# A change to a kernel

A Trainium2 kernel in raw Bass. Each change is traced through the code before it is run; then its result is given, and at the end why.

## The inputs

From the reference program:

~~~python
kernel_name = 'mk_prb_d2_jaxref_r8_18e831'
~~~

The reference program's inputs, by name, type and shape:

~~~text
L0_attn_x: float32 [4, 1024, 128]
L0_attn_Wq: float32 [128, 128]
L0_attn_bq: float32 [128]
L0_attn_Wk: float32 [128, 128]
L0_attn_bk: float32 [128]
L0_attn_Wv: float32 [128, 128]
L0_attn_bv: float32 [128]
L0_attn_Wo: float32 [128, 128]
L0_attn_bo: float32 [128]
L0_ffn_weight: float32 [128, 128]
L0_ffn_bias: float32 [128]
L1_attn_Wq: float32 [128, 1024]
L1_attn_Wk: float32 [128, 1024]
L1_attn_Wv: float32 [128, 1024]
L1_attn_Wf: float32 [128, 1024]
L1_attn_Wb: float32 [128, 16]
L1_attn_A_log: float32 [16]
L1_attn_dt_bias: float32 [1024]
L1_attn_Wg: float32 [128, 1024]
L1_attn_bg: float32 [1024]
L1_attn_Wo: float32 [1024, 128]
L1_attn_norm_w: float32 [64]
L1_ffn_Wqkv: float32 [6, 128, 3072]
L1_ffn_q_scale: float32 [6, 64]
L1_ffn_k_scale: float32 [6, 64]
L1_ffn_Wo: float32 [6, 1024, 128]
L1_ffn_ln_g: float32 [6, 128]
L1_ffn_ln_b: float32 [6, 128]
L1_ffn_W1: float32 [6, 128, 682]
L1_ffn_b1: float32 [6, 682]
L1_ffn_W2: float32 [6, 341, 128]
L1_ffn_b2: float32 [6, 128]
~~~

## The kernel

This version passes the check below. Parts that the changes do not touch are left out, as marked.

~~~python
from contextlib import ExitStack
import concourse.bass as bass
from concourse import mybir
F32 = mybir.dt.float32
BF16 = mybir.dt.bfloat16
I32 = mybir.dt.int32
ALU = mybir.AluOpType
ACT = mybir.ActivationFunctionType
AX_X = mybir.AxisListType.X
P = 128
B, T, C = 4, 1024, 128
NT = T // P
HEADS = 16
# ... lines 14 to 21 left out
D1 = 64
INNER = HEADS * D1
NCH = INNER // P
# ... lines 25 to 27 left out
WINDOW = 32
KEYS = WINDOW + P
# ... lines 30 to 32 left out
FTOK = 512
MASKED = -1e30
class Chain:
# ... lines 36 to 38 left out
    def mark(self, ins):
        self.n += 1
        ins.then_inc(self.sem, 1)
        return self.n
    def after(self, n=None):
        self.eng.wait_ge(self.sem, self.n if n is None else n)
    def do(self, ins):
        self.mark(ins)
# ... lines 47 to 59 stand in the diff
    with ExitStack() as ctx:
        sem = lambda n: ctx.enter_context(nc.semaphore(n))
        loaded, ident_zero, ident_set, zeroed = sem("ld_x"), sem("ld_id0"), sem("ld_id"), sem("ld_zero")
        block = ctx.enter_context(nc.Block())
        ident, identb, X, XA, XB = keep["ident"], keep["identb"], keep["X"], keep["XA"], keep["XB"]
        @block.sync
        def _(sp):
# ... lines 67 to 71 left out
        def _(pool):
# ... lines 73 to 80 left out
        def _(dve):
# ... lines 82 to 84 left out
def quantize(pool, ch, u, scale, out, a, g):
# ... lines 86 to 88 left out
    ch.do(pool.tensor_tensor(g, g, a, ALU.add))
    ch.do(pool.tensor_scalar(g, g, 8.0, None, ALU.add))
    ch.do(pool.tensor_tensor(u, u, g, ALU.mult))
    ch.do(pool.tensor_scalar(a, u, ROUND, -ROUND, ALU.add, ALU.add))
# ... lines 93 to 95 left out
    ch.do(pool.tensor_scalar(u, g, -14.0, None, ALU.add))
    ch.do(pool.tensor_tensor(u, u, g, ALU.mult))
    ch.do(pool.tensor_scalar(u, u, 56.0, 1.0 / 64.0, ALU.add, ALU.mult))
# ... lines 99 to 109 left out
def wide(mx):
    return mx.unsqueeze(2).broadcast_to([P, C // 32, 32])
def l0_phase(nc, io, keep):
    ident, identb, X, XA = keep["ident"], keep["identb"], keep["X"], keep["XA"]
    with ExitStack() as ctx:
        sem = lambda n: ctx.enter_context(nc.semaphore(n))
        sb = lambda n, s, d=F32: ctx.enter_context(nc.sbuf_tensor(n, s, d))
        ps = lambda n, s, d=F32: ctx.enter_context(nc.psum_tensor(n, s, d))
# ... lines 118 to 148 left out
        PT = sb("PT0", [P, 2, NT, P])
# ... lines 150 to 175 left out
        def _(sp):
            for dst, src in ((wqkv, "wqkv0"), (wo, "woT0"), (wraw, "w_ffn0"), (cos, "cos0"), (sin, "sin0")):
                sp.dma_start(dst[:], io[src]).then_inc(s["w_in"], 16)
# ... lines 179 to 184 left out
        def _(pool):
# ... lines 186 to 194 left out
            with rounds(pool) as b:
                with pool.Fori(0, NT) as i:
# ... lines 197 to 199 left out
                    pool.sem_inc(s["passed"], 1)
# ... lines 201 to 204 left out
                    pool.sem_inc(s["passed"], 1)
                    hh = lambda t, a: t[:, a * C:a * C + C].rearrange("p (h d) -> p h d", h=HEADS)
                    qd = Qtok[:, bass.ds(i, 1), :, :].rearrange("p a h d -> p (a h) d")
                    def put(t, k, src, a, m):
                        dst = t[:, :, a * D0:(a + m) * D0]
                        sr = hh(src, k)
                        if m > 1:
                            dst = dst.rearrange("p h (m d) -> p h m d", m=m)
# ... lines 213 to 225 left out
                pool.sem_inc(s["passed"], 1)
                with pool.Fori(0, NT) as i:
# ... lines 228 to 230 left out
                    pool.sem_inc(s["passed"], 1)
        @block.scalar
        def _(act):
            act.wait_ge(s["w_turned"], 1)
            act.activation(wdT[:], pX, ACT.Copy).then_inc(s["w_kept"], 1)
            with rounds(act) as b:
                with act.Fori(0, NT) as i:
                    n = b * NT + i
                    act.wait_ge(s["xn_turned"], n + 1)
                    act.activation(xnT[:], pX, ACT.Copy).then_inc(s["xn_kept"], 1)
                    act.wait_ge(s["k_turned"], n + 1)
                    act.activation(kT[:, :, bass.ds(i * P, P)], pTb[:], ACT.Copy).then_inc(s["k_kept"], 1)
                with act.Fori(0, NT) as i:
                    n = b * NT + i
                    act.wait_ge(s["q_turned"], n + 1)
                    act.activation(qTm[:], pTb[:], ACT.Copy).then_inc(s["q_kept"], 1)
                    act.wait_ge(s["qe_turned"], n + 1)
                    act.activation(qTe[:], pTb[:], ACT.Copy).then_inc(s["qe_kept"], 1)
                    for h in range(HEADS):
                        act.wait_ge(s["e_ready"], n * HEADS + h + 1)
                        if h >= 2:
                            act.wait_ge(s["o_ready"], n * HEADS + h - 1)
# ... lines 253 to 255 left out
                    act.activation(attT[:], pX, ACT.Copy).then_inc(s["out_kept"], 1)
                    act.activation(xdT[:], pX2, ACT.Copy).then_inc(s["out_kept"], 1)
                    act.wait_ge(s["xn2_turned"], n + 1)
                    act.activation(XA[:, bass.ds(b, 1), bass.ds(1 + i * P, P)].rearrange("p a t -> p (a t)"),
                                   pX, ACT.Copy).then_inc(s["xn2_kept"], 1)
        @block.tensor
        def _(pe):
# ... lines 263 to 266 left out
            with rounds(pe) as b:
                with pe.Fori(0, NT) as i:
# ... lines 269 to 277 left out
                    mm.then_inc(s["k_turned"], 1)
                    pe.wait_ge(s["k_kept"], n + 1)
                with pe.Fori(0, NT) as i:
                    n = b * NT + i
                    def turn_q(done, turned):
                        pe.wait_ge(s[done], n + 1)
# ... lines 284 to 299 left out
                    def values(h):
                        pe.wait_ge(s["exp_done"], n * HEADS + h + 1)
                        for j in range(NT):
                            mm = pe.matmul(oh[:, h, 0:D0 + 1], PT[:, h % 2, j, :], Vaug[:, j, h, :],
                                           start=(j == 0), stop=(j == NT - 1))
                        mm.then_inc(s["o_ready"], 1)
# ... lines 306 to 331 left out
        def _(dve):
# ... lines 333 to 339 left out
            with rounds(dve) as b:
                with dve.Fori(0, NT) as i:
                    n = b * NT + i
                    ch = Chain(dve, s["v_chain"])
                    ins = normalize(dve, ch, one(X, n), xn[:])
                    ins.then_inc(s["xn_ready"], 1)
# ... lines 346 to 351 left out
                    sn = nsin[:, bass.ds(i, 1), :].broadcast_to([P, 2 * HEADS, D0 // 2])
# ... lines 353 to 368 left out
                with dve.Fori(0, NT) as i:
# ... lines 370 to 380 left out
                    dve.wait_ge(s["q_turned"], n + 1)
# ... lines 382 to 387 left out
                    dve.wait_ge(s["o_ready"], n * HEADS + HEADS)
# ... lines 389 to 399 left out
def l1_attn_phase(nc, io, keep):
    ident, X, XA = keep["ident"], keep["X"], keep["XA"]
    with ExitStack() as ctx:
        sem = lambda n: ctx.enter_context(nc.semaphore(n))
        sb = lambda n, s, d=F32: ctx.enter_context(nc.sbuf_tensor(n, s, d))
        ps = lambda n, s, d=F32: ctx.enter_context(nc.psum_tensor(n, s, d))
# ... lines 406 to 412 left out
        dist, before = sb("dist", [P, P]), sb("before", [P, P])
# ... lines 414 to 422 left out
        sqa, sqb = sb("sqa1", [P, INNER]), sb("sqb1", [P, INNER])
        bt, bv = sb("bt1", [P, HEADS]), sb("bv1", [P, HEADS])
        ss, rr, tn = sb("ss1", [P, 2 * HEADS]), sb("rr1", [P, 2 * HEADS]), sb("tn1", [P, 2 * HEADS])
        qT, kT, qdT = sb("qT1", [P, NCH, P]), sb("kT1", [P, NCH, P]), sb("qdT1", [P, NCH, P])
# ... lines 427 to 434 left out
        heads = lambda t: t.rearrange("p (h d) -> p h d", d=D1)
# ... lines 436 to 447 left out
        def _(sp):
            load = lambda dst, src: sp.dma_start(dst, src).then_inc(s["w_in"], 16)
# ... lines 450 to 467 left out
        def _(pool):
            pool.wait_ge(s["w_in"], W_IN)
            with pool.Fori(0, B * NT) as n:
                ch = Chain(pool, s["p_chain"])
                pool.wait_ge(s["k_kept"], n + 1)
                pool.sem_inc(s["passed"], 1)
                pool.tensor_tensor(heads(kp[:]), heads(ks[:]), wide(kdec[:]), ALU.mult).then_inc(s["kp_ready"], 1)
                pool.wait_ge(s["f_kept"], n + 1)
                pool.sem_inc(s["passed"], 1)
                pool.wait_ge(s["r_ready"], n + 1)
                pool.sem_inc(s["passed"], 1)
# ... lines 479 to 481 left out
                pool.sem_inc(s["passed"], 1)
# ... lines 483 to 485 left out
        def _(act):
# ... lines 487 to 497 left out
            with act.Fori(0, B) as b:
                with act.Fori(0, NT) as i:
                    n = b * NT + i
                    act.activation(xT[:], XA[:, bass.ds(b, 1), bass.ds(1 + i * P, P)].rearrange("p a t -> p (a t)"),
                                   ACT.Copy).then_inc(s["x_kept"], 1)
                    for src, dst, r, k in ((PA, qs, "q_ready", "q_kept"), (PB, ks, "k_ready", "k_kept"),
                                           (PC, vs, "v_ready", "v_kept")):
                        act.wait_ge(s[r], n + 1)
                        act.activation(dst[:], flat(src), ACT.Silu).then_inc(s[k], 1)
                    act.wait_ge(s["k_kept"], n + 1)
                    act.activation(sqa[:], qs[:], ACT.Square).then_inc(s["sqq"], 1)
                    act.activation(sqb[:], ks[:], ACT.Square).then_inc(s["sqk"], 1)
                    act.wait_ge(s["b_ready"], n + 1)
                    act.activation(bt[:], PD[:, 0, 0:HEADS], ACT.Sigmoid).then_inc(s["b_kept"], 1)
                    for src, dst, r, k in ((PA, fs, "f_ready", "f_kept"), (PB, gs, "g_ready", "g_kept")):
                        act.wait_ge(s[r], n + 1)
                        act.activation(dst[:], flat(src), ACT.Sigmoid).then_inc(s[k], 1)
                    act.wait_ge(s["q_turned"], n + 1)
                    act.activation(qT[:], tiles(PC), ACT.Copy).then_inc(s["qT_kept"], 1)
                    act.wait_ge(s["k_turned"], n + 1)
                    act.activation(kT[:], tiles(PD), ACT.Copy).then_inc(s["kT_kept"], 1)
                    act.wait_ge(s["o1_ready"], n + 1)
                    act.activation(sqa[:], o1[:], ACT.Square).then_inc(s["sqo"], 1)
                    act.wait_ge(s["o_turned"], n + 1)
                    act.activation(oT[:], tiles(PC), ACT.Copy).then_inc(s["oT_kept"], 1)
                    act.wait_ge(s["y_kept"], n + 1)
        @block.tensor
        def _(pe):
# ... lines 526 to 528 left out
            with pe.Fori(0, B * NT) as n:
                def project(dst, k, bias, done):
                    for a in range(2):
                        r = slice(a * 512, a * 512 + 512)
                        mm = pe.matmul(dst[:, a, :], xT[:], W5[:, k, r], start=True, stop=(bias is None))
                        if bias is not None:
                            mm = pe.matmul(dst[:, a, :], ones[:], brow[:, bias, r], start=False, stop=True)
                    mm.then_inc(s[done], 1)
                def turn(dst, src, done):
                    for c in range(NCH):
                        mm = pe.transpose(tiles(dst)[:, c, :], src[:, c * P:c * P + P], ident[:])
                    mm.then_inc(s[done], 1)
# ... lines 541 to 549 left out
                pe.wait_ge(s["v_kept"], n + 1)
# ... lines 551 to 553 left out
                pe.wait_ge(s["qT_kept"], n + 1)
                pe.wait_ge(s["kT_kept"], n + 1)
# ... lines 556 to 574 left out
                mm.then_inc(s["o_ready"], 1)
# ... lines 576 to 583 left out
                pe.wait_ge(s["oT_kept"], n + 1)
# ... lines 585 to 589 left out
        def _(dve):
# ... lines 591 to 601 left out
            with dve.Fori(0, B) as b:
                dve.memset(St[:], 0.0).then_inc(s["st_zeroed"], 1)
                dve.wait_ge(s["st_zeroed"], b + 1)
                dve.sem_inc(s["passed"], 1)
                with dve.Fori(0, NT) as i:
                    n = b * NT + i
                    ch = Chain(dve, s["v_chain"])
                    dve.wait_ge(s["sqq"], n + 1)
                    ch.mark(dve.tensor_reduce(ss[:, 0:HEADS], heads(sqa[:]), AX_X, ALU.add))
                    dve.wait_ge(s["sqk"], n + 1)
                    ch.do(dve.tensor_reduce(ss[:, HEADS:2 * HEADS], heads(sqb[:]), AX_X, ALU.add))
                    ch.do(dve.tensor_scalar(ss[:], ss[:], L2_TINY, None, ALU.max))
                    rsqrt(dve, ch, rr[:], ss[:], tn[:])
                    dve.wait_ge(s["b_kept"], n + 1)
                    dve.tensor_tensor(bv[:], bt[:], rr[:, HEADS:2 * HEADS], ALU.mult).then_inc(s["r_ready"], 1)
                    dve.wait_ge(s["r_ready"], n + 1)
                    dve.wait_ge(s["v_kept"], n + 1)
                    dve.tensor_tensor(heads(vp[:]), heads(vs[:]), wide(bv[:]), ALU.mult).then_inc(s["vp_ready"], 1)
                    dve.wait_ge(s["q_turned"], n + 1)
                    dve.wait_ge(s["qT_kept"], n + 1)
# ... lines 622 to 627 left out
                    dve.wait_ge(s["o_ready"], n + 1)
                    dve.wait_ge(s["gq_ready"], n + 1)
                    dve.tensor_tensor(feat4(o1[:]), o_feat, feat4(fs[:]), ALU.mult).then_inc(s["o1_ready"], 1)
                    ch.do(dve.tensor_tensor(StA[:], St[:], A128[:].unsqueeze(2).broadcast_to([P, NCH, D1]), ALU.mult))
                    dve.wait_ge(s["st_ready"], n + 1)
                    ch.mark(dve.tensor_tensor(St[0:D1], StA[0:D1], tiles(PB)[0:D1, :, 0:D1], ALU.add))
                    dve.tensor_tensor(St[D1:P], StA[D1:P], tiles(PB)[D1:P, :, D1:P], ALU.add).then_inc(s["st_kept"], 1)
                    dve.wait_ge(s["sqo"], n + 1)
                    ch.do(dve.tensor_reduce(ss[:, 0:HEADS], heads(sqa[:]), AX_X, ALU.add))
                    ch.do(dve.tensor_scalar(ss[:, 0:HEADS], ss[:, 0:HEADS], 1.0 / D1, RMS_EPS, ALU.mult, ALU.add))
                    rsqrt(dve, ch, bv[:], ss[:, 0:HEADS], tn[:, 0:HEADS])
                    ch.do(dve.tensor_tensor(heads(o1[:]), heads(o1[:]), wide(bv[:]), ALU.mult))
# ... lines 640 to 642 left out
                    dve.tensor_tensor(one(X, n), PD[:, 0, 0:C], one(X, n), ALU.add).then_inc(s["y_kept"], 1)
                    dve.wait_ge(s["st_kept"], n + 1)
                    ch.close()
def l1_ffn_phase(nc, io, keep):
    ident, identb, XA, XB = keep["ident"], keep["identb"], keep["XA"], keep["XB"]
    with ExitStack() as ctx:
        sem = lambda n: ctx.enter_context(nc.semaphore(n))
        sb = lambda n, s, d=F32: ctx.enter_context(nc.sbuf_tensor(n, s, d))
        ps = lambda n, s, d=F32: ctx.enter_context(nc.psum_tensor(n, s, d))
        Wqkv = sb("Wqkv", [P, 3 * INNER])
        Wo = sb("Wo", [P, NCH, C])
        qsc, ksc = sb("qsc", [P, D1]), sb("ksc", [P, D1])
        rot = {k: sb(k, [P, NT, D1]) for k in ("cos_q", "sin_q", "cos_k", "sin_k")}
        tab = {k: sb("t_" + k, [P, NT, D1]) for k in rot}
        mask = sb("mask", [P, NT, 2 * KEYS], BF16)
        stays = sb("stays", [P, NT])
        W1 = sb("W1", [P, 2 * FFN])
        W2 = sb("W2", [P, 3, C])
        lng, lnb, b2 = sb("lng", [P, 1]), sb("lnb", [P, 1]), sb("b2", [P, 1])
# ... lines 662 to 675 stand in the diff
        on, oT = sb("on", [P, INNER]), sb("oT", [P, NCH, P])
        xf = sb("xf", [P, FTOK])
        st, mv = sb("st", [P, 4, 6]), sb("mv", [P, 4, 2])
        ve, rs, tv = sb("ve", [P, 4]), sb("rs", [P, 4]), sb("tv", [P, 4])
        xn, xnT = sb("xn", [P, 4, P]), sb("xnT", [P, FTOK])
        G, H = sb("G", [P, 3, FTOK]), sb("H", [P, 3, FTOK])
        PS, PO, PR = ps("PS", [P, 2, 512]), ps("PO", [P, 2, 512]), ps("PR", [P, 2, 512])
        PT1, PM = ps("PT1", [P, 512]), ps("PM", [P, 512])
        flat = lambda t: t[:].rearrange("p a k -> p (a k)")
        tiles = lambda t: t[:].rearrange("p a (c t) -> p (a c) t", t=P)
        heads = lambda t: t.rearrange("p (h d) -> p h d", d=D1)
        halves = lambda t: t.rearrange("p (h a j) -> p h a j", a=2, j=D1 // 2)
        wide = lambda t: t.unsqueeze(2).broadcast_to([P, HEADS, D1])
        yA = PM[:, P:2 * P]
        turned_p = PT1[:].rearrange("p (h t) -> p h t", t=P)
        turned_l = PM[0:WINDOW, 0:4 * WINDOW].rearrange("p (h t) -> p h t", t=WINDOW)
        fbank = [PS[:, 0, :], PS[:, 1, :], PO[:, 0, :], PO[:, 1, :], PR[:, 0, :], PR[:, 1, :]]
# ... lines 693 to 699 stand in the diff
        s = {n: sem("f_" + n) for n in names}
        AW, FW = 16 * 4, 16 * 13
        TILES, BLOCKS = B * NT, B * T // FTOK
        block = ctx.enter_context(nc.Block())
        @block.sync
        def _(sp):
            for k in rot:
                sp.dma_start(rot[k][:], io[k]).then_inc(s["consts"], 16)
            sp.dma_start(mask[:], io["mask"]).then_inc(s["consts"], 16)
            sp.dma_start(stays[:], io["stays"]).then_inc(s["consts"], 16)
            def at(name, l):
                a = io["L1_ffn_" + name]
                a = a[bass.ds(l, 1)]
                return a.rearrange("a m n -> (a m) n") if len(a.shape) == 3 else a
            def attn_weights(l):
                load = lambda dst, src: sp.dma_start(dst, src).then_inc(s["aw_in"], 16)
                load(Wqkv[:], at("Wqkv", l))
                load(Wo[:], at("Wo", l).rearrange("(c p) n -> p c n", p=P))
                load(qsc[:], at("q_scale", l).broadcast_to([P, D1]))
                load(ksc[:], at("k_scale", l).broadcast_to([P, D1]))
            def ffn_weights(l):
                load = lambda dst, src: sp.dma_start(dst, src).then_inc(s["fw_in"], 16)
# ... lines 722 to 734 left out
            with sp.Fori(0, DEPTH - 1) as l:
                sp.wait_ge(s["xb_kept"], (l + 1) * TILES)
# ... lines 737 to 740 left out
        def _(pool):
            pool.memset(kT[:], 0.0).then_inc(s["first"], 1)
            pool.memset(VL[:], 0.0).then_inc(s["first"], 1)
            pool.wait_ge(s["first"], 2)
            def shifted(dst, src, b, i, m, done, n):
                h = C // 2
                for k, (r, first) in enumerate(((slice(0, h), 1), (slice(h, C), 0))):
                    pool.tensor_copy(dst[r, :], src[r, bass.ds(b, 1), bass.ds(first + i * m, m)]
                                     .rearrange("p a t -> p (a t)")).then_inc(s[done], 1)
                    pool.wait_ge(s[done], 2 * n + k + 1)
                    pool.sem_inc(s["passed"], 1)
            with pool.Fori(0, DEPTH) as l:
                pool.wait_ge(s["xa_kept"], l * BLOCKS + 1)
                pool.sem_inc(s["passed"], 1)
# ... lines 755 to 766 stand in the diff
                    pool.sem_inc(s["passed"], 1)
                pool.wait_ge(s["xb_kept"], (l + 1) * TILES)
                pool.sem_inc(s["passed"], 1)
                with pool.Fori(0, B) as b:
                    with pool.Fori(0, T // FTOK) as i:
                        m = l * BLOCKS + b * (T // FTOK) + i
                        shifted(xf, XB, b, i, FTOK, "xf_ready", m)
                        pool.wait_ge(s["xf_turned"], m + 1)
                        pool.sem_inc(s["passed"], 1)
        @block.scalar
        def _(act):
            act.wait_ge(s["first"], 2)
            act.wait_ge(s["consts"], 16 * 6)
# ... lines 780 to 798 stand in the diff
                        act.wait_ge(s["p_turned"], 4 * n + g - 1)
                    for j in range(4):
                        h = 4 * g + j
                        ins = act.activation(Pr[:, g % 2, j, :], PS[:, j % 2, (j // 2) * KEYS:(j // 2 + 1) * KEYS],
# ... lines 803 to 840 stand in the diff
                with act.Fori(0, BLOCKS) as t:
                    m = l * BLOCKS + t
                    act.wait_ge(s["fw_in"], (l + 1) * FW)
                    act.wait_ge(s["xn_turned"], m + 1)
                    act.activation(xnT[:], fturn2, ACT.Identity, bias=lnb[:, 0:1], scale=lng[:, 0:1])\
                       .then_inc(s["xnT_kept"], 1)
                    for k, (f, w) in enumerate(FCH):
# ... lines 848 to 852 left out
        def _(pe):
            pe.wait_ge(s["consts"], 16 * 6)
            pe.wait_ge(s["first"], 2)
            with pe.Fori(0, DEPTH) as l:
                pe.wait_ge(s["aw_in"], (l + 1) * AW)
                pe.sem_inc(s["passed"], 1)
                def project(a, k, done, free):
                    for h in range(2):
                        if free:
                            pe.wait_ge(s[free[0]], 2 * free[1] + h + 1)
                        f = k * INNER + h * 512
                        pe.matmul(PR[:, h, :], xs[:], Wqkv[:, f:f + 512], start=True, stop=True)\
                            .then_inc(s[done], 1)
                def turn(src, done, free):
                    for h in range(2):
                        pe.wait_ge(s[free[0]], 2 * free[1] + h + 1)
                        for c in range(4 * h, 4 * h + 4):
                            mm = pe.transpose(PR[:, h, (c % 4) * P:(c % 4) * P + P], src[:, c * P:c * P + P], ident[:])
                        mm.then_inc(s[done], 1)
                def scores(n, i, g):
                    for a in range(2):
                        r = slice(a * D1, a * D1 + D1)
                        pe.matmul(PS[:, a, 0:2 * KEYS], identb[:],
                                  mask[:, bass.ds(i, 1), :].rearrange("p a k -> p (a k)"), start=True, stop=False)
                        for k in range(2):
                            c = 2 * g + k
                            mm = pe.matmul(PS[:, a, k * KEYS:k * KEYS + KEYS], qT[r, c, :], kT[r, c, :],
                                           start=False, stop=(k == 1))
                    mm.then_inc(s["s_ready"], 1)
                def turn_p(n, g):
                    for j in range(4):
                        pe.transpose(turned_p[:, j, :], Pr[:, g % 2, j, WINDOW:KEYS], ident[:])
                    for j in range(4):
# ... lines 886 to 959 stand in the diff
                pe.sem_inc(s["passed"], 1)
                with pe.Fori(0, BLOCKS) as t:
                    m = l * BLOCKS + t
                    pe.wait_ge(s["xf_ready"], 2 * m + 2)
                    for c in range(4):
                        mm = pe.transpose(fturn[:, c * P:c * P + P], xf[:, c * P:c * P + P], ident[:])
# ... lines 966 to 982 left out
        def _(dve):
            dve.wait_ge(s["consts"], 16 * 6)
            dve.sem_inc(s["xa_kept"], 1)
            with dve.Fori(0, DEPTH) as l:
                dve.wait_ge(s["aw_in"], (l + 1) * AW)
                dve.sem_inc(s["passed"], 1)
                ch = Chain(dve, s["v_chain"])
                for k, sc in (("q", qsc), ("k", ksc)):
                    ch.mark(dve.tensor_tensor(tab["cos_" + k][:], rot["cos_" + k][:],
                                              sc[:].unsqueeze(1).broadcast_to([P, NT, D1]), ALU.mult))
                    for a in range(2):
                        r, o = slice(a * hh, a * hh + hh), slice((1 - a) * hh, (1 - a) * hh + hh)
# ... lines 995 to 1018 stand in the diff
                        .then_inc(s["kr_ready"], 1)
                def keep_scales(ch):
                    ch.do(dve.tensor_scalar(rq8[:], rr[:, 0:HEADS], QK_SCALE, None, ALU.mult))
                def maxima(n, g, ch):
                    dve.wait_ge(s["s_ready"], 4 * n + g + 1)
                    q = slice(4 * g, 4 * g + 4)
                    ch.do(dve.tensor_reduce(mx[:, q].rearrange("p (c a) -> p a c", a=2),
                                            PS[:, :, 0:2 * KEYS].rearrange("p a (c j) -> p a c j", j=KEYS),
                                            AX_X, ALU.max))
                    dve.scalar_tensor_tensor(out=nb[:, q], in0=mx[:, q], scalar=-1.0, in1=rq8[:, q],
                                             op0=ALU.mult, op1=ALU.mult).then_inc(s["nb_ready"], 1)
                def keep_p(n, g, ch):
                    dve.wait_ge(s["p_turned"], 4 * n + g + 1)
                    ch.mark(dve.tensor_copy(PL[:, g % 2], turned_l))
                    ch.after()
                    dve.tensor_copy(PT[:, g % 2], turned_p).then_inc(s["p_kept"], 1)
                def output(n, t):
                    dve.wait_ge(s["y_ready"], n + 1)
                    here = lambda x: x[:, bass.ds(t // NT, 1), bass.ds(1 + (t % NT) * P, P)].rearrange("p a t -> p (a t)")
                    dve.tensor_tensor(here(XB), yA, here(XA), ALU.add).then_inc(s["xb_kept"], 1)
                def tile(n, t, ahead, behind):
                    ch = Chain(dve, s["v_chain"])
# ... lines 1041 to 1061 stand in the diff
                    ch.do(dve.reciprocal(rden[:], den[:]))
                    dve.wait_ge(s["o_ready"], n + 1)
# ... lines 1064 to 1077 stand in the diff
                output(last, TILES - 1)
                dve.wait_ge(s["fw_in"], (l + 1) * FW)
                dve.sem_inc(s["passed"], 1)
                with dve.Fori(0, B) as b:
                    with dve.Fori(0, T // FTOK) as i:
                        m = l * BLOCKS + b * (T // FTOK) + i
                        ch = Chain(dve, s["f_chain"])
# ... lines 1085 to 1091 left out
                        ch.do(dve.tensor_scalar(ve[:].unsqueeze(2), mv[:, :, 1:2], LN_EPS, None, ALU.add))
                        rsqrt(dve, ch, rs[:], ve[:], tv[:])
                        for c in range(4):
                            ins = dve.tensor_scalar(xn[:, c, :], fturn[:, c * P:c * P + P], mv[:, c, 0:1],
                                                    rs[:, c:c + 1], ALU.subtract, ALU.mult)
                        ins.then_inc(s["xn_ready"], 1)
                        for k, (f, w) in enumerate(FCH):
                            dve.wait_ge(s["hg_ready"], 6 * m + k + 4)
                            dve.wait_ge(s["g_ready"], 3 * m + k + 1)
                            dve.scalar_tensor_tensor(out=H[0:w, k, :], in0=fbank[3 + k][0:w, :], scalar=b1[0:w, k:k + 1],
                                                     in1=G[0:w, k, :], op0=ALU.add, op1=ALU.mult)\
                               .then_inc(s["h_ready"], 1)
                        dve.wait_ge(s["yf_ready"], m + 1)
                        here = lambda t: t[:, bass.ds(b, 1), bass.ds(1 + i * FTOK, FTOK)].rearrange("p a t -> p (a t)")
                        dve.scalar_tensor_tensor(out=here(XA), in0=fturn, scalar=b2[:, 0:1], in1=here(XB),
                                                 op0=ALU.add, op1=ALU.add).then_inc(s["xa_kept"], 1)
def store_phase(nc, io, keep):
    ident, X, XA = keep["ident"], keep["X"], keep["XA"]
    with ExitStack() as ctx:
        sem = lambda n: ctx.enter_context(nc.semaphore(n))
        tile = ctx.enter_context(nc.sbuf_tensor("tile", [P, 2, 4, P], F32))
        turned = ctx.enter_context(nc.psum_tensor("turned", [P, 2, 512], F32))
        copied, ready, added, stored = (sem(n) for n in ("z_copied", "z_ready", "z_added", "z_stored"))
# ... lines 1115 to 1117 left out
        def _(act):
            for q in range(QUADS):
                if q >= 2:
                    act.wait_ge(ready, q - 1)
                b, t = q // 2, 1 + (q % 2) * 4 * P
                act.activation(tile[:, q % 2].rearrange("p c t -> p (c t)"), XA[:, b, t:t + 4 * P], ACT.Copy)\
                   .then_inc(copied, 1)
        @block.tensor
        def _(pe):
            for q in range(QUADS):
# ... lines 1128 to 1132 left out
                mm.then_inc(ready, 1)
        @block.vector
        def _(dve):
            for q in range(QUADS):
                dve.wait_ge(ready, q + 1)
                here = X[:, 4 * q:4 * q + 4, :].rearrange("p n c -> p (n c)")
                dve.tensor_tensor(here, turned[:, q % 2, :], here, ALU.add).then_inc(added, 1)
        @block.sync
        def _(sp):
# ... lines 1142 to 1148 left out
def build(nc, io):
    with ExitStack() as ctx:
        keep = {
            "ident": ctx.enter_context(nc.sbuf_tensor("ident", [P, P], F32)),
            "identb": ctx.enter_context(nc.sbuf_tensor("identb", [P, P], BF16)),
            "X": ctx.enter_context(nc.sbuf_tensor("X", [P, B * NT, C], F32)),
# ... lines 1155 to 1159 left out
def constants():
# ... lines 1161 to 1178 left out
        out["cos_" + name] = tile((cos * s).astype(f))
        out["sin_" + name] = tile((sin * s).astype(f))
# ... lines 1181 to 1187 left out
    first = seen & (j >= WINDOW)
# ... lines 1189 to 1222 left out
~~~

## The check

Each version is built for the chip and then run in the instruction-level simulator with its race detector on. The run must end, and the outputs must be finite and agree with the reference within bounds. A version can fail by a data race, a semaphore race, a deadlock, NaN or inf, wrong values, a read of memory that it has not written, or a refusal by the build. The simulator fills memory that was never written with NaN and refuses most reads of bytes that still belong to an earlier tile. The race detector takes semaphore waits and drains, with what follows from them, as order. Queue order serves between TensorE's matmuls and transposes, except in the row-tile case below; on another engine it does not order a compute instruction's write after an earlier compute instruction's read, whatever the distance. It also counts as data races, when nothing orders them, two engines on one PSUM bank and 32-partition quadrant, reads included; two matmuls from different row tiles of one tiling mode into one bank and quadrant; and two Pool instructions in which different Q7 cores both read or both write the same 16 partitions, the cores being counted from each operand's start partition. A wait on an engine's compute instruction covers its earlier compute instructions. Most reads of SBUF or PSUM bytes last written under another tensor's name are refused, padding included.

## Change 1, to the kernel above

~~~diff
--- before.py
+++ after.py
@@ -47,13 +47,17 @@
         self.after()
     def close(self):
         self.after()
-def rsqrt(dve, ch, y, x, tmp):
+def rsqrt_start(dve, ch, y, x):
     ch.do(dve.tensor_scalar(y.bitcast(I32), x.bitcast(I32), 1, None, ALU.logical_shift_right))
     ch.do(dve.tensor_scalar(y.bitcast(I32), y.bitcast(I32), -1.0, 1597463007.0, ALU.mult, ALU.add))
-    for _ in range(3):
+def newton(dve, ch, y, x, tmp, steps):
+    for _ in range(steps):
         ch.do(dve.tensor_tensor(tmp, y, y, ALU.mult))
         ch.do(dve.scalar_tensor_tensor(out=tmp, in0=tmp, scalar=-0.5, in1=x, op0=ALU.mult, op1=ALU.mult))
         ch.do(dve.scalar_tensor_tensor(out=y, in0=tmp, scalar=1.5, in1=y, op0=ALU.add, op1=ALU.mult))
+def rsqrt(dve, ch, y, x, tmp):
+    rsqrt_start(dve, ch, y, x)
+    newton(dve, ch, y, x, tmp, 3)
 def one(t, n):
     return t[:, bass.ds(n, 1), :].rearrange("p a m -> p (a m)")
 def load_phase(nc, io, keep):
@@ -662,14 +666,15 @@
         b1 = sb("b1", [P, 6])
         warm = sb("warm", [P, 1])
         xs = sb("xs", [P, P])
-        t1q, t2q, t1k, t2k = (sb(n, [P, INNER]) for n in ("t1q", "t2q", "t1k", "t2k"))
+        q0, k0 = sb("q0", [P, INNER]), sb("k0", [P, INNER])
+        t2q, t2k = sb("t2q", [P, INNER]), sb("t2k", [P, INNER])
         sqa, sqb = sb("sqa", [P, INNER]), sb("sqb", [P, INNER])
         qr, kr = sb("qr", [P, INNER]), sb("kr", [P, INNER])
         ss, rr, tn = sb("ss", [P, 2 * HEADS]), sb("rr", [P, 2 * HEADS]), sb("tn", [P, 2 * HEADS])
         rq8 = sb("rq8", [P, HEADS])
         qT = sb("qT", [P, NCH, P])
         kT = sb("kT", [P, NCH, KEYS])
-        V, VL = sb("V", [P, INNER]), sb("VL", [WINDOW, INNER])
+        V, VL = sb("V", [P, 2, INNER]), sb("VL", [WINDOW, 2, INNER])
         mx, nb, den, rden = (sb(n, [P, HEADS]) for n in ("mx", "nb", "den", "rden"))
         Pr = sb("Pr", [P, 2, 4, KEYS])
         PT, PL = sb("PTs", [P, 2, 4, P]), sb("PLs", [WINDOW, 2, 4, WINDOW])
@@ -693,7 +698,7 @@
         fturn, fturn2 = PT1[:], PM[:]
         hh = D1 // 2
         names = ["consts", "passed", "warmed", "aw_in", "fw_in", "first", "v_chain", "f_chain", "xs_ready", "q_ready", "k_ready",
-                 "v_ready", "q_squared", "k_squared", "q_used", "k_used", "qr_ready", "ks_ready", "kr_ready", "v_kept",
+                 "v_ready", "q0_kept", "k0_kept", "q_squared", "k_squared", "q_cos", "q_sin", "k_used", "qr_ready", "ks_ready", "kr_ready", "v_kept",
                  "q_turned", "k_turned", "qT_kept", "kT_kept", "tail_kept", "s_ready", "nb_ready", "exp_done", "p_turned", "p_kept",
                  "o_ready", "on_ready", "o_turned", "oT_kept", "y_ready", "xb_kept", "xf_ready", "xf_turned",
                  "xn_ready", "xn_turned", "xnT_kept", "hg_ready", "g_ready", "h_ready", "yf_ready", "xa_kept"]
@@ -755,12 +760,22 @@
                 with pool.Fori(0, TILES) as t:
                     n = l * TILES + t
                     shifted(xs, XA, t // NT, t % NT, P, "xs_ready", n)
-                    pool.wait_ge(s["q_used"], 2 * n + 2)
+                    pool.wait_ge(s["q0_kept"], 2 * n + 2)
                     pool.sem_inc(s["passed"], 1)
-                    pool.tensor_tensor(qr[:], t1q[:], t2q[:], ALU.add).then_inc(s["qr_ready"], 1)
-                    pool.wait_ge(s["k_used"], 2 * n + 2)
+                    pool.tensor_tensor(sqa[:], q0[:], q0[:], ALU.mult).then_inc(s["q_squared"], 1)
+                    pool.tensor_tensor(heads(qr[:]), heads(q0[:]), tab["cos_q"][:, bass.ds(t % NT, 1), :]
+                                       .broadcast_to([P, HEADS, D1]), ALU.mult).then_inc(s["q_cos"], 1)
+                    pool.wait_ge(s["k0_kept"], 2 * n + 2)
                     pool.sem_inc(s["passed"], 1)
-                    pool.tensor_tensor(kr[:], t1k[:], t2k[:], ALU.add).then_inc(s["ks_ready"], 1)
+                    pool.tensor_tensor(sqb[:], k0[:], k0[:], ALU.mult).then_inc(s["k_squared"], 1)
+                    pool.wait_ge(s["q_cos"], n + 1)
+                    pool.sem_inc(s["passed"], 1)
+                    pool.wait_ge(s["q_sin"], n + 1)
+                    pool.sem_inc(s["passed"], 1)
+                    pool.tensor_tensor(qr[:], qr[:], t2q[:], ALU.add).then_inc(s["qr_ready"], 1)
+                    pool.wait_ge(s["k_used"], n + 1)
+                    pool.sem_inc(s["passed"], 1)
+                    pool.tensor_tensor(kr[:], kr[:], t2k[:], ALU.add).then_inc(s["ks_ready"], 1)
                     pool.wait_ge(s["v_ready"], 2 * n + 2)
                     pool.sem_inc(s["passed"], 1)
                     pool.wait_ge(s["ks_ready"], n + 1)
@@ -780,19 +795,15 @@
             with act.Fori(0, DEPTH) as l:
                 act.activation(warm[:, 0:1], stays[:, 0:1], ACT.Exp).then_inc(s["warmed"], 1)
                 act.wait_ge(s["warmed"], 2 * l + 1)
-                def square(a, dst, ready, done):
+                def keep(a, dst, ready, done):
                     for k in range(2):
                         act.wait_ge(s[ready], 2 * a + k + 1)
-                        act.activation(dst[:, 512 * k:512 * k + 512], PR[:, k, :], ACT.Square).then_inc(s[done], 1)
+                        act.activation(dst[:, 512 * k:512 * k + 512], PR[:, k, :], ACT.Copy).then_inc(s[done], 1)
                 def keep_turned(n, dst, ready, done):
                     for k in range(2):
                         act.wait_ge(s[ready], 2 * n + k + 1)
                         act.activation(dst[:, 4 * k:4 * k + 4], PR[:, k, :].rearrange("p (c t) -> p c t", t=P),
                                        ACT.Copy).then_inc(s[done], 1)
-                def keep_values(a):
-                    for k in range(2):
-                        act.wait_ge(s["v_ready"], 2 * a + k + 1)
-                        act.activation(V[:, 512 * k:512 * k + 512], PR[:, k, :], ACT.Copy).then_inc(s["v_kept"], 1)
                 def exps(n, g):
                     act.wait_ge(s["nb_ready"], 4 * n + g + 1)
                     if g >= 2:
@@ -803,38 +814,41 @@
                                              ACT.Exp, bias=nb[:, h:h + 1], scale=rq8[:, h:h + 1],
                                              accum_out=den[:, h:h + 1])
                     ins.then_inc(s["exp_done"], 1)
-                def tile(n, t, ahead, behind):
+                def tile(n, t, e, ahead, behind):
                     exps(n, 0)
                     if ahead:
-                        square(n + 1, sqa, "q_ready", "q_squared")
+                        if behind:
+                            act.wait_ge(s["ks_ready"], n + 1)
+                        keep(n + 1, q0, "q_ready", "q0_kept")
                     if behind:
                         keep_turned(n - 1, oT, "o_turned", "oT_kept")
                     exps(n, 1)
                     if ahead:
-                        square(n + 1, sqb, "k_ready", "k_squared")
+                        keep(n + 1, k0, "k_ready", "k0_kept")
+                    if behind:
+                        act.wait_ge(s["o_ready"], n)
+                    act.activation(VL[:, e, :], V[P - WINDOW:P, e, :], ACT.Copy).then_inc(s["tail_kept"], 1)
                     exps(n, 2)
+                    if ahead:
+                        keep(n + 1, V[:, 1 - e, :], "v_ready", "v_kept")
+                        keep_turned(n + 1, qT, "q_turned", "qT_kept")
                     exps(n, 3)
                     act.activation(kT[:, :, 0:WINDOW], kT[:, :, P:KEYS], ACT.Copy, scale=stays[:, bass.ds(t % NT, 1)])\
                        .then_inc(s["tail_kept"], 1)
-                    if ahead:
-                        keep_turned(n + 1, qT, "q_turned", "qT_kept")
-                        act.wait_ge(s["tail_kept"], 2 * n + 1)
+                    act.wait_ge(s["tail_kept"], 2 * n + 2)
+                    if ahead:
                         keep_turned(n + 1, kT[:, :, WINDOW:KEYS], "k_turned", "kT_kept")
-                    act.wait_ge(s["o_ready"], n + 1)
-                    act.activation(VL[:], V[P - WINDOW:P, :], ACT.Copy).then_inc(s["tail_kept"], 1)
-                    act.wait_ge(s["tail_kept"], 2 * n + 2)
-                    if ahead:
-                        keep_values(n + 1)
                 first, last = l * TILES, l * TILES + (TILES - 1)
-                square(first, sqa, "q_ready", "q_squared")
-                square(first, sqb, "k_ready", "k_squared")
+                keep(first, q0, "q_ready", "q0_kept")
+                keep(first, k0, "k_ready", "k0_kept")
+                keep(first, V[:, 0, :], "v_ready", "v_kept")
                 keep_turned(first, qT, "q_turned", "qT_kept")
                 keep_turned(first, kT[:, :, WINDOW:KEYS], "k_turned", "kT_kept")
-                keep_values(first)
-                tile(first, 0, True, False)
-                with act.Fori(1, TILES - 1) as t:
-                    tile(l * TILES + t, t, True, True)
-                tile(last, TILES - 1, False, True)
+                tile(first, 0, 0, True, False)
+                with act.Fori(0, TILES // 2 - 1) as t:
+                    tile(l * TILES + 2 * t + 1, 2 * t + 1, 1, True, True)
+                    tile(l * TILES + 2 * t + 2, 2 * t + 2, 0, True, True)
+                tile(last, TILES - 1, 1, False, True)
                 keep_turned(last, oT, "o_turned", "oT_kept")
                 act.activation(warm[:, 0:1], stays[:, 0:1], ACT.Gelu).then_inc(s["warmed"], 1)
                 act.wait_ge(s["warmed"], 2 * l + 2)
@@ -886,74 +900,78 @@
                         mm = pe.transpose(turned_l[:, j, :], Pr[0:WINDOW, g % 2, j, 0:WINDOW],
                                           ident[0:WINDOW, 0:WINDOW])
                     mm.then_inc(s["p_turned"], 1)
-                def values(n, g):
+                def values(n, e, g):
                     pe.wait_ge(s["p_kept"], 4 * n + g + 1)
                     for j in range(4):
                         f = slice((4 * g + j) * D1, (4 * g + j) * D1 + D1)
                         o = PO[:].rearrange("p a k -> p (a k)")
-                        pe.matmul(o[:, f], PT[:, g % 2, j, :], V[:, f], start=True, stop=True)
-                        mm = pe.matmul(o[0:WINDOW, f], PL[:, g % 2, j, :], VL[:, f],
+                        pe.matmul(o[:, f], PT[:, g % 2, j, :], V[:, e, f], start=True, stop=True)
+                        mm = pe.matmul(o[0:WINDOW, f], PL[:, g % 2, j, :], VL[:, 1 - e, f],
                                        start=False, stop=True, skip_group_check=True)
                     if g == 3:
                         mm.then_inc(s["o_ready"], 1)
-                def output(n, free):
+                def turn_o(n, free):
                     pe.wait_ge(s["on_ready"], n + 1)
                     turn(on, "o_turned", free)
+                def output(n):
                     pe.wait_ge(s["oT_kept"], 2 * n + 2)
                     for c in range(NCH):
                         mm = pe.matmul(yA, Wo[:, c, :], oT[:, c, :], start=(c == 0), stop=(c == NCH - 1))
                     mm.then_inc(s["y_ready"], 1)
-                def tile(n, i, ahead, behind):
+                def tile(n, i, e, ahead, behind):
                     pe.wait_ge(s["qT_kept"], 2 * n + 2)
                     pe.wait_ge(s["kT_kept"], 2 * n + 2)
                     scores(n, i, 0)
                     if ahead:
                         pe.wait_ge(s["xs_ready"], 2 * (n + 1) + 2)
-                        project(n + 1, 0, "q_ready", ("v_kept", n))
+                        project(n + 1, 0, "q_ready", ("kT_kept", n))
                     if behind:
-                        output(n - 1, ("q_used", n + 1) if ahead else ("v_kept", n))
+                        turn_o(n - 1, ("q0_kept", n + 1) if ahead else ("kT_kept", n))
                     pe.wait_ge(s["exp_done"], 4 * n + 1)
                     scores(n, i, 1)
                     if behind:
+                        output(n - 1)
+                    if ahead:
+                        project(n + 1, 1, "k_ready", ("oT_kept", n - 1) if behind else ("q0_kept", n + 1))
+                    if behind:
                         pe.wait_ge(s["xb_kept"], n)
                     turn_p(n, 0)
-                    if ahead:
-                        project(n + 1, 1, "k_ready", ("oT_kept", n - 1) if behind else ("q_used", n + 1))
-                    pe.wait_ge(s["v_kept"], 2 * n + 2)
-                    values(n, 0)
                     pe.wait_ge(s["exp_done"], 4 * n + 2)
                     scores(n, i, 2)
+                    values(n, e, 0)
                     turn_p(n, 1)
-                    values(n, 1)
+                    if ahead:
+                        project(n + 1, 2, "v_ready", ("k0_kept", n + 1))
                     pe.wait_ge(s["exp_done"], 4 * n + 3)
                     scores(n, i, 3)
+                    if ahead:
+                        pe.wait_ge(s["qr_ready"], n + 2)
+                        turn(qr, "q_turned", ("v_kept", n + 1))
+                    values(n, e, 1)
                     turn_p(n, 2)
-                    if ahead:
-                        pe.wait_ge(s["qr_ready"], n + 2)
-                        turn(qr, "q_turned", ("k_used", n + 1))
-                    values(n, 2)
+                    values(n, e, 2)
+                    if ahead:
+                        pe.wait_ge(s["kr_ready"], n + 2)
+                        turn(kr, "k_turned", ("qT_kept", n + 1))
                     pe.wait_ge(s["exp_done"], 4 * n + 4)
                     turn_p(n, 3)
-                    if ahead:
-                        pe.wait_ge(s["kr_ready"], n + 2)
-                        turn(kr, "k_turned", ("qT_kept", n + 1))
-                    values(n, 3)
-                    if ahead:
-                        project(n + 1, 2, "v_ready", ("kT_kept", n + 1))
-                start, last = l * TILES, l * TILES + (TILES - 1)
-                pe.wait_ge(s["xs_ready"], 2 * start + 2)
-                project(start, 0, "q_ready", None)
-                project(start, 1, "k_ready", ("q_used", start))
-                pe.wait_ge(s["qr_ready"], start + 1)
-                turn(qr, "q_turned", ("k_used", start))
-                pe.wait_ge(s["kr_ready"], start + 1)
-                turn(kr, "k_turned", ("qT_kept", start))
-                project(start, 2, "v_ready", ("kT_kept", start))
-                tile(start, 0, True, False)
-                with pe.Fori(1, TILES - 1) as t:
-                    tile(l * TILES + t, t % NT, True, True)
-                tile(last, NT - 1, False, True)
-                output(last, ("oT_kept", last - 1))
+                    values(n, e, 3)
+                first, last = l * TILES, l * TILES + (TILES - 1)
+                pe.wait_ge(s["xs_ready"], 2 * first + 2)
+                project(first, 0, "q_ready", None)
+                project(first, 1, "k_ready", ("q0_kept", first))
+                project(first, 2, "v_ready", ("k0_kept", first))
+                pe.wait_ge(s["qr_ready"], first + 1)
+                turn(qr, "q_turned", ("v_kept", first))
+                pe.wait_ge(s["kr_ready"], first + 1)
+                turn(kr, "k_turned", ("qT_kept", first))
+                tile(first, 0, 0, True, False)
+                with pe.Fori(0, TILES // 2 - 1) as t:
+                    tile(l * TILES + 2 * t + 1, (2 * t + 1) % NT, 1, True, True)
+                    tile(l * TILES + 2 * t + 2, (2 * t + 2) % NT, 0, True, True)
+                tile(last, NT - 1, 1, False, True)
+                turn_o(last, ("oT_kept", last - 1))
+                output(last)
                 pe.wait_ge(s["fw_in"], (l + 1) * FW)
                 pe.sem_inc(s["passed"], 1)
                 pe.wait_ge(s["xb_kept"], (l + 1) * TILES)
@@ -995,24 +1013,28 @@
                         ch.mark(dve.tensor_tensor(tab["sin_" + k][:, :, r], rot["sin_" + k][:, :, r],
                                                   sc[:, o].unsqueeze(1).broadcast_to([P, NT, hh]), ALU.mult))
                 ch.close()
-                def rotate(a, i, k, ta, tb, ready, squared, used):
-                    for h in range(2):
-                        r = slice(512 * h, 512 * h + 512)
-                        dve.wait_ge(s[ready], 2 * a + h + 1)
-                        dve.wait_ge(s[squared], 2 * a + h + 1)
-                        cs = tab["cos_" + k][:, bass.ds(i, 1), :].broadcast_to([P, HEADS // 2, D1])
-                        dve.tensor_tensor(heads(ta[:, r]), heads(PR[:, h, :]), cs, ALU.mult)
-                        for e in range(2):
-                            sn = tab["sin_" + k][:, bass.ds(i, 1), e * hh:e * hh + hh]\
-                                .broadcast_to([P, HEADS // 2, hh])
-                            ins = dve.tensor_tensor(halves(tb[:, r])[:, :, e, :], halves(PR[:, h, :])[:, :, 1 - e, :],
-                                                    sn, ALU.mult)
-                        ins.then_inc(s[used], 1)
-                def norms(ch):
+                def rotate(i, k, src, dst):
+                    for e in range(2):
+                        sn = tab["sin_" + k][:, bass.ds(i, 1), e * hh:e * hh + hh].broadcast_to([P, HEADS, hh])
+                        ins = dve.tensor_tensor(halves(dst[:])[:, :, e, :], halves(src[:])[:, :, 1 - e, :], sn, ALU.mult)
+                    return ins
+                def rotate_q(a, i):
+                    dve.wait_ge(s["q0_kept"], 2 * a + 2)
+                    rotate(i, "q", q0, t2q).then_inc(s["q_sin"], 1)
+                def rotate_k(a, i):
+                    dve.wait_ge(s["k0_kept"], 2 * a + 2)
+                    cs = tab["cos_k"][:, bass.ds(i, 1), :].broadcast_to([P, HEADS, D1])
+                    dve.tensor_tensor(heads(kr[:]), heads(k0[:]), cs, ALU.mult)
+                    rotate(i, "k", k0, t2k).then_inc(s["k_used"], 1)
+                def norm_q(a, ch):
+                    dve.wait_ge(s["q_squared"], a + 1)
                     ch.mark(dve.tensor_reduce(ss[:, 0:HEADS], heads(sqa[:]), AX_X, ALU.add))
+                def norm_k(a, ch):
+                    dve.wait_ge(s["k_squared"], a + 1)
                     ch.do(dve.tensor_reduce(ss[:, HEADS:2 * HEADS], heads(sqb[:]), AX_X, ALU.add))
                     ch.do(dve.tensor_scalar(ss[:], ss[:], L2_TINY, None, ALU.max))
-                    rsqrt(dve, ch, rr[:], ss[:], tn[:])
+                    rsqrt_start(dve, ch, rr[:], ss[:])
+                    newton(dve, ch, rr[:], ss[:], tn[:], 1)
                 def scale_k(a):
                     dve.wait_ge(s["ks_ready"], a + 1)
                     dve.tensor_tensor(heads(kr[:]), heads(kr[:]), wide(rr[:, HEADS:2 * HEADS]), ALU.mult)\
@@ -1041,21 +1063,26 @@
                     maxima(n, 0, ch)
                     i = (t + 1) % NT
                     if ahead:
-                        rotate(n + 1, i, "q", t1q, t2q, "q_ready", "q_squared", "q_used")
+                        rotate_q(n + 1, i)
+                    maxima(n, 1, ch)
                     if behind:
                         output(n - 1, t - 1)
-                    maxima(n, 1, ch)
+                    if ahead:
+                        rotate_k(n + 1, i)
                     keep_p(n, 0, ch)
-                    if ahead:
-                        rotate(n + 1, i, "k", t1k, t2k, "k_ready", "k_squared", "k_used")
                     maxima(n, 2, ch)
+                    if ahead:
+                        norm_q(n + 1, ch)
                     keep_p(n, 1, ch)
                     if ahead:
-                        norms(ch)
+                        norm_k(n + 1, ch)
                     maxima(n, 3, ch)
-                    keep_p(n, 2, ch)
-                    if ahead:
+                    if ahead:
+                        newton(dve, ch, rr[:], ss[:], tn[:], 2)
+                        keep_p(n, 2, ch)
                         scale_k(n + 1)
+                    else:
+                        keep_p(n, 2, ch)
                     keep_p(n, 3, ch)
                     if ahead:
                         keep_scales(ch)
@@ -1064,14 +1091,16 @@
                     dve.tensor_tensor(heads(on[:]), PO[:].rearrange("p a (h d) -> p (a h) d", d=D1), wide(rden[:]),
                                       ALU.mult).then_inc(s["on_ready"], 1)
                     ch.close()
-                start, last = l * TILES, l * TILES + (TILES - 1)
-                rotate(start, 0, "q", t1q, t2q, "q_ready", "q_squared", "q_used")
-                rotate(start, 0, "k", t1k, t2k, "k_ready", "k_squared", "k_used")
+                first, last = l * TILES, l * TILES + (TILES - 1)
+                rotate_q(first, 0)
+                rotate_k(first, 0)
                 ch = Chain(dve, s["v_chain"])
-                norms(ch)
-                scale_k(start)
+                norm_q(first, ch)
+                norm_k(first, ch)
+                newton(dve, ch, rr[:], ss[:], tn[:], 2)
+                scale_k(first)
                 keep_scales(ch)
-                tile(start, 0, True, False)
+                tile(first, 0, True, False)
                 with dve.Fori(1, TILES - 1) as t:
                     tile(l * TILES + t, t, True, True)
                 tile(last, TILES - 1, False, True)
~~~

### Trace

1. Hunks in order.
- `rsqrt` is split into `rsqrt_start` and `newton`.
- Buffers: `t1q`/`t1k` become `q0`/`k0`. `V` and `VL` gain a slot dimension of 2.
- Semaphores: `q0_kept`, `k0_kept`, `q_cos` and `q_sin` arrive, and `q_used` leaves.
- Pool: it squares `q0` and `k0` into `sqa` and `sqb`, and computes the cosine product of q from `tab["cos_q"]` into `qr`.
- Scalar: it copies the PR halves to `q0`, `k0` and `V[:, slot]`. The `VL` copy moves earlier, the qT keep moves before `exps(n, 3)`, and tiles are unrolled by two.
- Tensor: `values` takes `e`. `output` is split into `turn_o` and `output`. PR releases are renamed and the `v_kept` wait before `values` is removed.
- Vector: `rotate` reads SBUF. `norms` is split, with one Newton step in `norm_k` and two later.

2. Does the split change the numbers? The old code ran 3 steps, and the new one runs `newton(..., 1)` plus `newton(..., 2)`. `rr` is next read by `scale_k`, after the two steps, and each is a `ch.do`. The arithmetic is the same.

3. Space. The growth is 4096 B for `V` and 4096 B for `VL`. A rough sum of the phase:
- weights, tables, mask and scales, about 42.7 KB;
- `xs` and eight INNER-wide buffers, 33.3 KB;
- qT, kT, V and VL, 25.6 KB;
- Pr, PT, PL, on and oT, 18.4 KB;
- FFN buffers, 18.4 KB;
- X, XA, XB and identities, about 50 KB.

That is near 190 KB with small tiles, under the 208 KiB or so that is usable. It is not close enough to need exact bytes.

4. PR banks. In a middle tile n, half h goes through these uses:
- project q waits `kT_kept` 2n+h+1;
- `turn_o(n-1)` waits `q0_kept` 2(n+1)+h+1;
- project k waits `oT_kept` 2(n-1)+h+1;
- project v waits `k0_kept`;
- turn q waits `v_kept`, and turn k waits `qT_kept`.

Each release is made by the Scalar copy that read the half before. In the first tile, project k waits `q0_kept` n+1. In the last tile, `turn_o` waits `kT_kept` n. No PR reader is left uncovered.

5. PM bank. `output(n-1)` writes `yA`, in the bank that also holds `turned_l`. Are the Vector reads of `turned_l` for tile n-1 over? `values(n-1, ., 3)` waited `p_kept` 4(n-1)+4, which follows both copies. `turn_p(n, 0)` then waits `xb_kept` n, so the read of `yA` is done. Both directions are covered.

6. V slots. `e` goes 0, 1, 0, ..., 1 for t = 0 to 31, and the loop of 15 trips covers tiles 1 to 30. `values(n)` reads `V[:, e]`. Its removed `v_kept` wait is replaced by `turn(qr, "q_turned", ("v_kept", n + 1))` in the tile before, or by the prologue turn. The Scalar write to `V[:, 1 - e]` in tile n comes after `act.wait_ge(s["o_ready"], n)`, so the matmuls of tile n-1 are over. Scalar's own `VL` read of that slot was closed by `tail_kept` 2n. Scalar's `VL` copy reads V written by Scalar itself. Waiting on `o_ready` n, or on `nb_ready` in the first tile, reaches Tensor's `v_kept` wait.

7. VL slots. Tile n reads `VL[:, 1 - e]`, written by tile n-1. Scalar writes it before the kT keep, and Tensor waits `kT_kept` 2n+2. The first tile of layer 0 reads slot 1, which Pool's memset filled before `first` reached 2. The write of `VL[:, e]` in tile n could meet reads by tile n-1, and `o_ready` n covers those. At a layer start, `keep_turned(last, oT, ...)` follows `o_turned`, after all values.

8. The early qT keep. Tensor issues `scores(n, i, 3)` before `turn(qr, ...)`. The wait on `q_turned` therefore covers the last score that reads qT. `exps(n, 3)` needs only `nb_ready` 4n+4.

9. Deadlock at tile n. Scalar stops at qT until `q_turned`. Tensor needs `qr_ready` n+2 and `v_kept`. Pool needs `q0_kept`, `k0_kept`, `q_cos` and `q_sin`, and Vector gives `q_sin` after `maxima(n, 0)`. Vector's `maxima(n, 3)` needs scores 3, already issued, and `k_squared` from Pool. `keep_p(n, 2)` needs `turn_p(n, 2)`, which precedes Tensor's wait on `kr_ready`. `scale_k` then releases that wait. No cycle appears.

10. Vector neighbours. `norm_q` marks its write of `ss`, and the chain's later `after()` calls cover it. The `sqa` rewrite by Pool for tile m follows `q0_kept` of m, itself after `nb_ready` of tile m-1, so after `norm_q(m-1)`. Scalar's overwrite of `q0` waits `ks_ready`, after Pool's reads and its `q_sin` wait. These are ordered.

11. New operand: Pool reads `tab["cos_q"][:, bass.ds(t % NT, 1), :]`. Who writes those bytes? Vector does, in each layer: `ch.mark(dve.tensor_tensor(tab["cos_" + k][:], ...))`, closed by `ch.close()`. That increments only `v_chain`, on which Pool never waits. Formerly only Vector read the tables, and Pool waited on Vector's `q_used`.

12. Could another chain reach Pool in the first tile of layer 0? Pool's waits are:
- `first` ≥ 2, its own memsets;
- `xa_kept` ≥ 1, met by `dve.sem_inc(s["xa_kept"], 1)`, which precedes the table writes;
- `xs_ready`, its own;
- `q0_kept` ≥ 2, from Scalar.

Scalar's `keep(first, q0, ...)` waits `q_ready`, after `first`, `consts` and its own `warmed`. Tensor's `project(first, 0, "q_ready", None)` waits `xs_ready`, `aw_in`, `consts` and `first`. None of these comes from Vector after the tables. Vector's first increment past `ch.close()` is `q_sin`, and Pool waits on that only after the cosine multiply.

13. Does layer 1 differ? Pool waits `xa_kept` ≥ BLOCKS+1 = 9: the initial increment plus 8 blocks of layer 0. Vector's last increment there again comes before the rewrite of the tables for layer 1. Pool's read of `tab["cos_q"]` in tile 32 may meet that write too. Tiles after the first are safe through `q_sin`.

14. Might it be NaN first? The cosine table is Vector's first multiply after `aw_in`, while Pool's read follows a matmul and a Scalar copy on the same `aw_in`. The values are probably right in simulated time, yet no semaphore orders the pair, which is what the detector tests.

15. Weighing: everything else traced is closed. The unordered write by Vector and read by Pool of `tab["cos_q"]` in each layer's first tile exists on every schedule. The forecast is a data race report.

Verdict before the run: it fails with a data race (chance of passing: 4 in 100).

### Result

The version failed with a data race.

~~~text
RaceCondition: Single-core race (core 0)
READ(t_cos_q) without proper synchronization with prior op WRITE(t_cos_q) which is DVE instruction #3665, but this READ is only synchronized with DVE instructions through #3664.
Prior Instruction I-3069 : DVE TensorTensor out=[dt.float32@t_cos_q_set:[[512, 128], [1, 512]]] in=[dt.float32@cos_q_set:[[512, 128], [1, 512]], dt.float32@qsc_set:[[64, 128], [0, 8], [1, 64]]] op=AluOpType.mult  update:S[f_v_chain]++1
Current Instruction I-1751 :  PL TensorTensor out=[dt.float32@qr_set:[[1024, 128], [1, 1024]]] in=[dt.float32@q0_set:[[1024, 128], [1, 1024]], dt.float32@t_cos_q_set:R[Pool_tmp_1756][[512, 128], [0, 16], [1, 64]]] op=AluOpType.mult  update:S[f_q_cos]++1
~~~

## Trying a fix

Steps 11 to 13 already found this fault. The message's read of `t_cos_q` is Pool's cosine multiply, signalling `f_q_cos`; DVE instruction #3665 is the table multiply on `f_v_chain`, and Pool is ordered only through #3664. A repair can signal Pool after `ch.close()` in every layer.

~~~diff
--- before.py
+++ after.py
@@ -699,5 +699,5 @@
         hh = D1 // 2
         names = ["consts", "passed", "warmed", "aw_in", "fw_in", "first", "v_chain", "f_chain", "xs_ready", "q_ready", "k_ready",
-                 "v_ready", "q0_kept", "k0_kept", "q_squared", "k_squared", "q_cos", "q_sin", "k_used", "qr_ready", "ks_ready", "kr_ready", "v_kept",
+                 "v_ready", "tab_ready", "q0_kept", "k0_kept", "q_squared", "k_squared", "q_cos", "q_sin", "k_used", "qr_ready", "ks_ready", "kr_ready", "v_kept",
                  "q_turned", "k_turned", "qT_kept", "kT_kept", "tail_kept", "s_ready", "nb_ready", "exp_done", "p_turned", "p_kept",
                  "o_ready", "on_ready", "o_turned", "oT_kept", "y_ready", "xb_kept", "xf_ready", "xf_turned",
@@ -756,4 +756,6 @@
                     pool.sem_inc(s["passed"], 1)
             with pool.Fori(0, DEPTH) as l:
+                pool.wait_ge(s["tab_ready"], l + 1)
+                pool.sem_inc(s["passed"], 1)
                 pool.wait_ge(s["xa_kept"], l * BLOCKS + 1)
                 pool.sem_inc(s["passed"], 1)
@@ -1014,4 +1016,5 @@
                                                   sc[:, o].unsqueeze(1).broadcast_to([P, NT, hh]), ALU.mult))
                 ch.close()
+                dve.sem_inc(s["tab_ready"], 1)
                 def rotate(i, k, src, dst):
                     for e in range(2):
~~~

Vector raises `tab_ready` only after `ch.close()` has waited for all six table multiplies, and Pool waits for `l + 1` before its tiles, so both first-tile reads are ordered. Vector's next rewrite follows its `ks_ready` wait in `scale_k`, which covers Pool's last table read. Vector needs only `aw_in` before signalling, so no cycle arises. One more semaphore is a small cost. A second fault hidden behind the first remains the main risk. Chance of passing: 85 in 100.

The patched version passed the check.

The run confirms that `tab_ready` closes the race and that no second fault showed; the patched version was not run on a chip. It cures the fault. At layer starts it gives up overlap of Pool's `shifted` and square of `q0` with the table writes; a wait just before the cosine multiply would leave that overlap possible, but it was not run.

"Vector needs only `aw_in`" is false: it also waits for `consts`, and in a later layer it must first finish the layer before. "Both first-tile reads" guesses at `DEPTH`, which is left out.

## Why change 1 failed

Engines run independently and only semaphores order them: the Trainium skill's architecture page says so and calls unsynchronised access to the same memory a real hazard. Before the change only Vector read the tables, after its own `ch.close()`, and Pool took Vector's results behind `q_used`.

On a chip Pool could therefore read stale or unwritten table values; whether its timing would do so is not run.

The trace in hindsight. The forecast was right, with the right cause. Steps 11 and 12 decided it.

Step 8 is false in "`exps(n, 3)` needs only `nb_ready` 4n+4": it also waits `p_turned` 4n+g-1 = 4n+2. Tensor issues `turn_p(n, 1)` before `turn(qr, ...)`, so nothing hangs.

Step 13's 8+1 = 9 recounts correctly. Step 14's "probably right in simulated time" was a guess and stays not run. The sums in step 3 rest partly on the left-out `FFN`. The patched version settles the doubts on space, the slots of `V` and `VL`, PR releases and deadlock for the simulator.

To carry over. When an operation moves to another engine, list every operand, tables set up outside the loop included, and trace the order from each operand's writer to the new reader, and from that reader to the writer's next rewrite, in every trip, the first trip of each outer loop included. A chain semaphore waited on only by the writing engine orders nothing for the new one, unless the writer raises after that wait a semaphore whose waits reach the new reader, as `tab_ready` does.
